# Attention schedule re-cut from key-block steps to single-head units, with row-maxima windows and PSUM use numbering rearranged

A Trainium2 kernel in raw Bass, reviewed for correctness before it was run.

## The reference

~~~python
import numpy as np
import jax
import jax.numpy as jnp
def _softmax(x, axis=-1):
    return jax.nn.softmax(x, axis=axis)
def _gelu(x):
    return jax.nn.gelu(x, approximate=True)
def _silu(x):
    return jax.nn.silu(x)
def _sigmoid(x):
    return jax.nn.sigmoid(x)
def _layernorm(x, axis=-1, eps=1e-05):
    m = jnp.mean(x, axis=axis, keepdims=True)
    v = jnp.var(x, axis=axis, keepdims=True)
    return (x - m) / jnp.sqrt(v + eps)
def _scatter_add(tgt, idx, src, axis=0):
    return tgt.at[idx].add(src)
def _segment_sum(src, seg, n):
    return jax.ops.segment_sum(src, seg, n)
kernel_name = 'mk_flamingo_gated_d1_seqx_r4_e5b247'
def setup_inputs(seed: int=0):
    np.random.seed(seed)
    _w = jnp.asarray
    def _rec_inputs():
        import jax
        import jax.numpy as jnp
        _rk = jax.random.key(seed)
        x = -0.0002928 + 1 * jax.random.normal(jax.random.fold_in(_rk, 1), (8, 512, 256), jnp.float32)
        _lenS = 512 - jax.random.randint(jax.random.fold_in(_rk, 7), (8,), 0, max(1, 512 // 4) + 1, jnp.int32)
        _lenS2 = 512 - jax.random.randint(jax.random.fold_in(_rk, 8), (8,), 0, max(1, 512 // 4) + 1, jnp.int32)
        _ctx_512P = jax.random.normal(jax.random.fold_in(_rk, 11), (8, 16, 128), jnp.float32)
        _ctx_512c = jax.random.dirichlet(jax.random.fold_in(_rk, 511), 0.3 * jnp.ones((16,), jnp.float32), (8, 512))
        _ctx_512t = jnp.einsum('bsk,bkd->bsd', _ctx_512c, _ctx_512P)
        _ctx_512t = _ctx_512t * jax.lax.rsqrt(jnp.mean(jnp.square(_ctx_512t)) + 1e-12) * 0.953939
        ctx_512 = 0.00222621 + 0.99962 * (_ctx_512t + 0.3 * jax.random.normal(jax.random.fold_in(_rk, 611), (8, 512, 128), jnp.float32))
        _g = jax.random.normal(jax.random.fold_in(_rk, 9001), (2, 1), jnp.float32)
        _g = jnp.sign(_g) * jnp.maximum(jnp.abs(_g), 1.0) + (_g == 0) * 1.0
        g_xattn = _g[0]
        g_ffn = _g[1]
        return (x, ctx_512, g_xattn, g_ffn)
    x, ctx_512, g_xattn, g_ffn = _rec_inputs()
    def _L0_xattn_setup():
        import jax, jax.numpy as jnp
        import numpy as np
        B, T, TC, C, CC, H = (2, 512, 128, 256, 128, 16)
        D = C // H
        def _heads(t):
            b, l, _ = t.shape
            return t.reshape(b, l, H, D).transpose(0, 2, 1, 3)
        key = jax.random.key(seed)
        ks = jax.random.split(key, 18)
        w = lambda k, i, o: jax.random.normal(k, (i, o), jnp.float32) / np.sqrt(i).astype(np.float32)
        return {'x': jax.random.normal(ks[0], (B, T, C), jnp.float32), 'cross_input': jax.random.normal(ks[1], (B, TC, CC), jnp.float32), 'Wk': w(ks[2], C, C), 'bk': jnp.zeros((C,), jnp.float32), 'Wq': w(ks[3], C, C), 'bq': jnp.zeros((C,), jnp.float32), 'Wv': w(ks[4], C, C), 'bv': jnp.zeros((C,), jnp.float32), 'Wck': w(ks[5], CC, C), 'bck': jnp.zeros((C,), jnp.float32), 'Wcq': w(ks[6], C, C), 'bcq': jnp.zeros((C,), jnp.float32), 'Wcv': w(ks[7], CC, C), 'bcv': jnp.zeros((C,), jnp.float32), 'Wp': w(ks[8], C, C), 'bp': jnp.zeros((C,), jnp.float32)}
    _L0_xattn_all = _L0_xattn_setup()
    _L0_xattn_in = {k: v for k, v in _L0_xattn_all.items() if k in ('Wk', 'bk', 'Wq', 'bq', 'Wv', 'bv', 'Wck', 'bck', 'Wcq', 'bcq', 'Wcv', 'bcv', 'Wp', 'bp')}
    del _L0_xattn_all
    def _L0_ffn_setup():
        import jax, jax.numpy as jnp
        import numpy as np
        B, S, D_MODEL, D_HIDDEN = (4, 512, 256, 1024)
        def act_quant(x):
            scale = 127.0 / jnp.clip(jnp.max(jnp.abs(x), axis=-1, keepdims=True), 1e-05)
            return jnp.clip(jnp.round(x * scale), -128, 127) / scale
        def weight_quant(w):
            scale = 1.0 / jnp.clip(jnp.mean(jnp.abs(w)), 1e-05)
            return jnp.clip(jnp.round(w * scale), -1, 1) / scale
        def bit_linear(x, w):
            xq = x + jax.lax.stop_gradient(act_quant(x) - x)
            wq = w + jax.lax.stop_gradient(weight_quant(w) - w)
            return jnp.einsum('bsd,hd->bsh', xq, wq)
        def depthwise_conv1d(x_bcl, w, b):
            y = jax.lax.conv_general_dilated(x_bcl, w, window_strides=(1,), padding=[(1, 1)], dimension_numbers=('NCH', 'OIH', 'NCH'), feature_group_count=x_bcl.shape[1])
            return y + b[None, :, None]
        key = jax.random.key(seed)
        ks = jax.random.split(key, 5)
        lim1 = 1.0 / np.sqrt(D_MODEL)
        lim2 = 1.0 / np.sqrt(D_HIDDEN)
        limc = 1.0 / np.sqrt(3.0)
        return {'x': jax.random.normal(ks[0], (B, S, D_MODEL), dtype=jnp.float32), 'w1': jax.random.uniform(ks[1], (D_HIDDEN, D_MODEL), jnp.float32, -lim1, lim1), 'conv_w': jax.random.uniform(ks[2], (D_HIDDEN, 1, 3), jnp.float32, -limc, limc), 'conv_b': jax.random.uniform(ks[3], (D_HIDDEN,), jnp.float32, -limc, limc), 'w2': jax.random.uniform(ks[4], (D_MODEL, D_HIDDEN), jnp.float32, -lim2, lim2)}
    _L0_ffn_all = _L0_ffn_setup()
    _L0_ffn_in = {k: v for k, v in _L0_ffn_all.items() if k in ('w1', 'conv_w', 'conv_b', 'w2')}
    del _L0_ffn_all
    return {'x': x, 'ctx_512': ctx_512, 'g_xattn': g_xattn, 'g_ffn': g_ffn, 'L0_xattn_Wk': _L0_xattn_in['Wk'], 'L0_xattn_bk': _L0_xattn_in['bk'], 'L0_xattn_Wq': _L0_xattn_in['Wq'], 'L0_xattn_bq': _L0_xattn_in['bq'], 'L0_xattn_Wv': _L0_xattn_in['Wv'], 'L0_xattn_bv': _L0_xattn_in['bv'], 'L0_xattn_Wck': _L0_xattn_in['Wck'], 'L0_xattn_bck': _L0_xattn_in['bck'], 'L0_xattn_Wcq': _L0_xattn_in['Wcq'], 'L0_xattn_bcq': _L0_xattn_in['bcq'], 'L0_xattn_Wcv': _L0_xattn_in['Wcv'], 'L0_xattn_bcv': _L0_xattn_in['bcv'], 'L0_xattn_Wp': _L0_xattn_in['Wp'], 'L0_xattn_bp': _L0_xattn_in['bp'], 'L0_ffn_w1': _L0_ffn_in['w1'], 'L0_ffn_conv_w': _L0_ffn_in['conv_w'], 'L0_ffn_conv_b': _L0_ffn_in['conv_b'], 'L0_ffn_w2': _L0_ffn_in['w2']}
def reference(x, ctx_512, g_xattn, g_ffn, L0_xattn_Wk, L0_xattn_bk, L0_xattn_Wq, L0_xattn_bq, L0_xattn_Wv, L0_xattn_bv, L0_xattn_Wck, L0_xattn_bck, L0_xattn_Wcq, L0_xattn_bcq, L0_xattn_Wcv, L0_xattn_bcv, L0_xattn_Wp, L0_xattn_bp, L0_ffn_w1, L0_ffn_conv_w, L0_ffn_conv_b, L0_ffn_w2):
    import jax
    import jax.numpy as jnp
    def _L0_xattn_ref(x, cross_input, Wk, bk, Wq, bq, Wv, bv, Wck, bck, Wcq, bcq, Wcv, bcv, Wp, bp):
        import jax, jax.numpy as jnp
        import numpy as np
        B, T, TC, C, CC, H = (2, 512, 128, 256, 128, 16)
        D = C // H
        def _heads(t):
            b, l, _ = t.shape
            return t.reshape(b, l, H, D).transpose(0, 2, 1, 3)
        scale = np.float32(1.0 / np.sqrt(D))
        q = _heads(x @ Wq + bq)
        k = _heads(x @ Wk + bk)
        v = _heads(x @ Wv + bv)
        att = jnp.einsum('bhqd,bhkd->bhqk', q, k) * scale
        causal = jnp.tril(jnp.ones((T, T), bool))
        att = jnp.where(causal[None, None], att, -jnp.inf)
        y = jnp.einsum('bhqk,bhkd->bhqd', jax.nn.softmax(att, axis=-1), v)
        qc = _heads(x @ Wcq + bcq)
        kc = _heads(cross_input @ Wck + bck)
        vc = _heads(cross_input @ Wcv + bcv)
        attc = jnp.einsum('bhqd,bhkd->bhqk', qc, kc) * scale
        y = y + jnp.einsum('bhqk,bhkd->bhqd', jax.nn.softmax(attc, axis=-1), vc)
        y = y.transpose(0, 2, 1, 3).reshape(x.shape[0], T, C)
        return y @ Wp + bp
    def _L0_ffn_ref(x, w1, conv_w, conv_b, w2):
        import jax, jax.numpy as jnp
        import numpy as np
        B, S, D_MODEL, D_HIDDEN = (4, 512, 256, 1024)
        def act_quant(x):
            scale = 127.0 / jnp.clip(jnp.max(jnp.abs(x), axis=-1, keepdims=True), 1e-05)
            return jnp.clip(jnp.round(x * scale), -128, 127) / scale
        def weight_quant(w):
            scale = 1.0 / jnp.clip(jnp.mean(jnp.abs(w)), 1e-05)
            return jnp.clip(jnp.round(w * scale), -1, 1) / scale
        def bit_linear(x, w):
            xq = x + jax.lax.stop_gradient(act_quant(x) - x)
            wq = w + jax.lax.stop_gradient(weight_quant(w) - w)
            return jnp.einsum('bsd,hd->bsh', xq, wq)
        def depthwise_conv1d(x_bcl, w, b):
            y = jax.lax.conv_general_dilated(x_bcl, w, window_strides=(1,), padding=[(1, 1)], dimension_numbers=('NCH', 'OIH', 'NCH'), feature_group_count=x_bcl.shape[1])
            return y + b[None, :, None]
        h = bit_linear(x, w1)
        h = depthwise_conv1d(h.transpose(0, 2, 1), conv_w, conv_b)
        h = h.transpose(0, 2, 1)
        h = jax.nn.silu(h)
        return bit_linear(h, w2)
    x = x + jnp.tanh(g_xattn[0]) * _L0_xattn_ref(_layernorm(x, axis=-1), ctx_512, L0_xattn_Wk, L0_xattn_bk, L0_xattn_Wq, L0_xattn_bq, L0_xattn_Wv, L0_xattn_bv, L0_xattn_Wck, L0_xattn_bck, L0_xattn_Wcq, L0_xattn_bcq, L0_xattn_Wcv, L0_xattn_bcv, L0_xattn_Wp, L0_xattn_bp)
    x = x + jnp.tanh(g_ffn[0]) * _L0_ffn_ref(_layernorm(x, axis=-1), L0_ffn_w1, L0_ffn_conv_w, L0_ffn_conv_b, L0_ffn_w2)
    return x
_drawn_inputs = setup_inputs
def setup_inputs(seed=0):
    import zlib
    import numpy as np
    out = dict(_drawn_inputs(seed))
    spreads = {'L0_xattn_bk': (0.0, 0.8),
     'L0_xattn_bq': (0.0, 0.766),
     'L0_xattn_bv': (0.0, 0.1),
     'L0_xattn_bck': (0.0, 0.8),
     'L0_xattn_bcq': (0.0, 0.503),
     'L0_xattn_bcv': (0.0, 0.1),
     'L0_xattn_bp': (0.0, 0.1)}
    factors = {}
    for name, (base, spread) in spreads.items():
        noise = np.random.default_rng([zlib.crc32(name.encode()), seed]).standard_normal(out[name].shape)
        drawn = base * np.exp(spread * noise) if base else spread * noise
        out[name] = jnp.asarray(drawn.astype(out[name].dtype))
    for name, factor in factors.items():
        out[name] = (out[name] * factor).astype(out[name].dtype)
    return out
~~~

## The kernel before

This version passed the check below.

Parts that the change does not touch are left out, as marked.

~~~python
from contextlib import ExitStack
import concourse.bass as bass
from concourse import mybir
P = 128
B, T, C = 8, 512, 256
CC = 128
H, D = 16, 16
F = 1024
NT = T // P
CH = C // P
HH = H // CH
G, GH = 4, 4
NF = F // P
PARTS = 6
KR = PARTS * D
KS_ROWS = KR + 2
MASKED = -1.0e37
MAGIC = 12582912.0
QMAX = 127.0
EPS = 1e-5
SCALE = 1.0 / D ** 0.5
NEWTON = 4
ALU = mybir.AluOpType
ACT = mybir.ActivationFunctionType
F32 = mybir.dt.float32
BF16 = mybir.dt.bfloat16
I32 = mybir.dt.int32
AX = mybir.AxisListType
KINDS = ("q", "k", "qc", "kc")
QUERY = {"q": True, "k": False, "qc": True, "kc": False}
FIRST_BLOCKS = {True: (0, 1, 2), False: (2, 1, 0)}
REPEATS = {True: ((0, 48, 32), (0, 80, 16)), False: ((16, 48, 32), (32, 80, 16))}
MAX_BANKS = []
for _typ in range(2):
    for _t in range(NT):
        _n = {0: 4, 1: 2}.get(_t, 1) if _typ == 0 else 1
        MAX_BANKS += [(_typ, _t, _h, _n) for _h in range(0, GH, _n)]
NMAX = len(MAX_BANKS)
NST = 8
MAXES, ST_BANKS, STEPS = G * NMAX, G * NST * GH, G * NST
M1, M2, M3 = 20, 12, 14
M1_NORM, M1_PROJECT, M1_SHIFT = 0, (4, 12), (10, 11, 18, 19)
M2_TURN, M2_YT, M2_PROJECT = 0, 8, 10
M3_ZQT, M3_UNSCALE, M3_TILE, M3_MAX, M3_RESCALE, M3_OUT = 0, 1, 2, 10, 11, 12
SLOTS = 3
def width(step):
    return T if step >= NT else T - P * step
def plan(first, last):
    more = [[[] for _ in range(NST)] for _ in range(G)]
    for n in range(6):
        more[0][n // 2].append(("project", 0, (1, n)))
    for g in range(G):
        more[g][6].append(("turn", 0, (g, 0)))
        if g:
            more[g][1].append(("turn", 0, (g - 1, 1)))
    if not first:
        more[0][0].append(("ffn_norm", -1, ()))
        more[0][3].append(("ffn_in", -1, ()))
        for i in range(NF + 2):
            more[(4 + i) // NST][(4 + i) % NST].append(("ffn_tile", -1, (i,)))
        more[1][6].append(("ffn_max", -1, ()))
        more[1][7].append(("ffn_scale", -1, ()))
        for i in range(NF):
            more[2][i].append(("ffn_quant", -1, (i,)))
        more[3][0].append(("ffn_out", -1, ()))
    if not last:
        more[1][0].append(("load", 1, ()))
        more[1][3].append(("norm", 1, ()))
        more[2][0].append(("norm_turn", 1, ()))
        for n in range(6):
            more[2][n // 2].append(("project", 1, (0, n)))
    more[2][3].append(("residual", 0, ()))
    ahead = [(0, 2, True), (0, 3, False), (1, 0, True), (1, 1, False)]
    if last:
        ahead[2:] = [None, None]
    steps = []
    for g in range(G):
        for s in range(NST):
            steps += more[g][s] + [("attend", 0, (g, s))]
            if ahead[g]:
                off, of, late = ahead[g]
                n = 2 * s - NST if late else s
                cuts = (n, n + 2) if late else (n, n + 1)
                if n >= 0:
                    steps.append(("maxima", off, (of, NMAX * cuts[0] // NST, NMAX * cuts[1] // NST)))
        steps.append(("finish", 0, (g,)))
        if ahead[g]:
            steps.append(("shift", ahead[g][0], (ahead[g][1],)))
    return steps + [("turn", 0, (G - 1, 1)), ("output", 0, ())]
def opening():
    steps = [("load", 0, ()), ("norm", 0, ()), ("norm_turn", 0, ())]
    steps += [("project", 0, (0, n)) for n in range(6)]
    for g in range(G // 2):
        steps += [("maxima", 0, (g, 0, NMAX)), ("shift", 0, (g,))]
    return steps
def closing():
    return ([("ffn_norm", 0, ()), ("ffn_in", 0, ())] + [("ffn_tile", 0, (i,)) for i in range(NF + 2)]
            + [("ffn_max", 0, ()), ("ffn_scale", 0, ())] + [("ffn_quant", 0, (i,)) for i in range(NF)]
            + [("ffn_out", 0, ())])
def run(eng, todo):
    def take(steps, b):
        for name, ahead, args in steps:
            if name in todo:
                todo[name](b + ahead, *args)
    take(opening(), 0)
    take(plan(True, False), 0)
    take(plan(False, False), 1)
    with eng.Fori(2, B - 1) as b:
        take(plan(False, False), b)
    take(plan(False, True), B - 1)
    take(closing(), B - 1)
def wait(eng, sem, count):
    if not (isinstance(count, int) and count <= 0):
        eng.wait_ge(sem, count)
class Chain:
    def __init__(self, eng, sem, per_batch):
        self.eng, self.sem, self.per = eng, sem, per_batch
    def begin(self, b):
        self.base, self.n = b * self.per, 0
    def add(self, ins):
        ins.then_inc(self.sem, 1)
        self.n += 1
    def settle(self):
        self.eng.wait_ge(self.sem, self.base + self.n)
    def link(self, ins):
        self.add(ins)
        self.settle()
    def end(self):
        assert self.n == self.per, self.n
def flamingo_layer(nc, x, ctx_in, g_xattn, g_ffn, Wk, bk, Wq, bq, Wv, bv, Wck, bck, Wcq, bcq, Wcv, bcv,
                   Wp, bp, w1, conv_w, conv_b, w2, out):
    with ExitStack() as stack:
        def sb(name, shape, dt=F32):
            return stack.enter_context(nc.sbuf_tensor(name, shape, dt))
        def ps(name, shape, dt=F32):
            return stack.enter_context(nc.psum_tensor(name, shape, dt))
        def sem(name):
            return stack.enter_context(nc.semaphore(name))
        split_dram = nc.dram_tensor("split_parts", (len(KINDS), 3, C, T), BF16).ap()
        ident = sb("ident", [P, P])
        ident_bf = sb("ident_bf", [P, P], BF16)
        ones = sb("ones", [P, P])
        zero = sb("zero", [P, 1])
        mask_q = sb("mask_q", [P, P], BF16)
        mask_k = sb("mask_k", [P, P], BF16)
        W = {k: sb("w_" + k, [P, 1 if k in ("kc", "vc") else CH, C]) for k in ("q", "k", "qc", "kc", "v", "vc", "p")}
        bias = {k: sb("b_" + k, [P, CH]) for k in KINDS}
# ... lines 148 to 224 left out
        ROOT_STEPS = NT + 10 + 3 * NEWTON
        NORM_CHAIN = ROOT_STEPS
        FFN_CHAIN = ROOT_STEPS + NT + 5 + NT
        MAX_CHAIN = 4
        SETUP_CHAIN = 19
        DMAS_OF_SETUP = 13
# ... lines 231 to 238 left out
        def _(sp):
# ... lines 240 to 247 left out
            for k, v in (("q", bq), ("k", bk), ("qc", bcq), ("kc", bck)):
                sp.dma_start(bias[k][:, :], v.rearrange("(a p) -> p a", p=P), allow_slow_non_contiguous=True).then_inc(weights_in, 16)
            sp.dma_start(conv_taps[:, :, :], conv_w.rearrange("(i p) o c -> p i (o c)", p=P)).then_inc(weights_in, 16)
            sp.dma_start(conv_bias[:, :], conv_b.rearrange("(i p) -> p i", p=P), allow_slow_non_contiguous=True).then_inc(weights_in, 16)
            def load(b):
                wait(sp, m1_full, use1(b - 1, M1_NORM + NT))
                sp.dma_start(x_in[:, :, :], x[b].rearrange("(t p) c -> p t c", p=P)).then_inc(x_loaded, 16)
                sp.dma_start(c_in[:, :, :], ctx_in[b].rearrange("(t p) c -> p t c", p=P)).then_inc(c_loaded, 16)
            def project(b, half, n):
                if n >= len(KINDS):
                    return
# ... lines 259 to 269 left out
                for fr, to, cnt in REPEATS[QUERY[kind]]:
                    sp.dma_start(stacks[kind][to:to + cnt, heads, :],
                                 stacks[kind][fr:fr + cnt, heads, :]).then_inc(stacks_in[half], 16)
            def shift(b, g):
                sp.wait_ge(m1_free, use1(b, M1_SHIFT[g] + 1))
                for n, kind in enumerate(("q", "qc")):
                    for part in range(2):
                        sp.dma_start(stacks[kind][KR + part:KR + part + 1, g * GH:(g + 1) * GH, :],
                                     shifts[n * GH:(n + 1) * GH, part, :]).then_inc(shifts_in[g], 16)
            def residual(b):
                wait(sp, m2_free, use2(b, 0))
                sp.dma_start(x_res[:, :, :], x[b].rearrange("(t p) c -> p t c", p=P)).then_inc(res_loaded, 16)
            def ffn_out(b):
                sp.wait_ge(m3_free, use3(b + 1, 0))
                sp.dma_start(out[b].rearrange("(t p) c -> p t c", p=P), x_mid[:, :, :]).then_inc(out_done, 16)
# ... lines 285 to 287 left out
        def _(pool):
# ... lines 289 to 295 left out
            pool.wait_ge(zeroed, 5)
            for m in (ident, ident_bf):
                pool.affine_select(out=m[:, :], in_=m[:, :], compare_op=ALU.not_equal, fill=1.0, base=0,
                                   pattern=[[-1, P]], channel_multiplier=1).then_inc(const_ready, 1)
            pool.affine_select(out=mask_q[:, :], in_=mask_q[:, :], compare_op=ALU.is_ge, fill=MASKED, base=0,
                               pattern=[[-1, P]], channel_multiplier=1).then_inc(const_ready, 1)
            pool.affine_select(out=mask_k[:, :], in_=mask_k[:, :], compare_op=ALU.is_ge, fill=MASKED, base=0,
                               pattern=[[1, P]], channel_multiplier=-1).then_inc(const_ready, 1)
            pool.wait_ge(setup_chain, SETUP_CHAIN)
            for kind in ("k", "kc"):
                pool.memset(stacks[kind][KR:KS_ROWS, :, :], 1.0).then_inc(ones_rows, 1)
            def project(b, half, n):
                if n >= len(KINDS):
                    return
                nth = b * 2 * len(KINDS) + half * len(KINDS) + n
                pool.wait_ge(m1_free, use1(b, M1_PROJECT[half] + n + 1))
                pool.tensor_tensor(parts[:, n % 2, 1, :], rest[:, n % 2, :], zero[:, :].to_broadcast([P, T]),
                                   ALU.add).then_inc(mid_ready, 1)
                pool.wait_ge(mid_ready, nth + 1)
                pool.tensor_tensor(parts[:, n % 2, 2, :], rest[:, n % 2, :], parts[:, n % 2, 1, :],
                                   ALU.subtract).then_inc(low_ready, 1)
            def residual(b):
                pool.wait_ge(res_loaded, (b + 1) * 16)
                for t in range(NT):
                    pool.tensor_tensor(x_res[:, t, :], x_res[:, t, :], bp_all[:, :], ALU.add).then_inc(res_ready, 1)
            def turn(b, g, typ):
                if typ == 1:
                    pool.wait_ge(m2_free, use2(b, M2_TURN + 2 * g + 2))
                    both = y_self[:, :, g * GH:(g + 1) * GH, :]
                    pool.tensor_tensor(both, both, y_ctx[:, :, :, :], ALU.add).then_inc(y_ready, 1)
            def ffn_quant(b, i):
                if i == 0:
                    pool.wait_ge(m3_free, use3(b, M3_RESCALE + 1))
                wait(pool, hq_ready, b * NF + max(0, i - 1))
                pool.tensor_tensor(scaled[:, i % 2, :], act2[:, i, :], rescale[:, :], ALU.mult).then_inc(scaled_ready, 1)
            run(pool, dict(project=project, residual=residual, turn=turn, ffn_quant=ffn_quant))
        @block.scalar
        def _(act):
            act.wait_ge(rows_in, 16 * 5)
            act.activation(rows[:, 3 * C:3 * C + 2], rows[:, 3 * C:3 * C + 2], ACT.Tanh).then_inc(tanh_done, 1)
            act.wait_ge(weights_in, 16 * DMAS_OF_SETUP)
            def norm_turn(b):
                for t in range(NT):
                    act.wait_ge(m1_full, use1(b, M1_NORM + t + 1))
                    act.activation(xT[:, :, t * P:(t + 1) * P], ps_m1[:, 0:3 * P].rearrange("p (a c) -> p a c", c=P),
                                   ACT.Copy).then_inc(m1_free, 1)
            def project(b, half, n):
                if n < len(KINDS):
                    nth = b * 2 * len(KINDS) + half * len(KINDS) + n
                    act.wait_ge(m1_full, use1(b, M1_PROJECT[half] + n + 1))
                    wait(act, parts_out, (nth - 1) * 16)
                    act.activation(parts[:, n % 2, 0, :], ps_m1[:, :], ACT.Identity,
                                   bias=bias[KINDS[n]][:, half:half + 1]).then_inc(high_ready, 1)
            def shift(b, g):
                act.wait_ge(m1_full, use1(b, M1_SHIFT[g] + 1))
                wait(act, shifts_in[(g - 1) % G], 64 * (b + (1 if g else 0)))
                act.activation(shifts[:, 0, :], ps_m1[0:2 * GH, :], ACT.Copy).then_inc(shift_high, 1)
            def copy_y(b, g, typ):
                act.wait_ge(pv_done, b * STEPS + g * NST + (typ + 1) * NT)
                wait(act, m2_full, use2(b, M2_TURN + 2 * (g - 1) + typ + 1) if g else use2(b - 1, M2_TURN + 2 * (G - 1) + typ + 1))
                act.activation(y_raw[:, typ, :], ps_y[:, :], ACT.Copy).then_inc(y_copied, 1)
            def attend(b, g, s):
                w = width(s)
                step = b * STEPS + g * NST + s
                wait(act, pv_done, step - 1)
                for hh in range(GH):
                    act.wait_ge(st_full, step * GH + hh + 1)
                    act.activation(probs[:, s % 2, hh, 0:w], ps_st[:, hh % 2, 0:w], ACT.Exp,
                                   scale=SCALE).then_inc(probs_ready, 1)
                if s == NT:
                    copy_y(b, g, 0)
            def finish(b, g):
                copy_y(b, g, 1)
            def output(b):
                for n in range(2):
                    act.wait_ge(m2_full, use2(b, M2_YT + n + 1))
                    act.activation(yT[:, :, 2 * n * P:2 * (n + 1) * P], ps_m2[:, :].rearrange("p (a c) -> p a c", a=CH),
                                   ACT.Copy).then_inc(m2_free, 1)
            def ffn_in(b):
                act.wait_ge(m3_full, use3(b, M3_ZQT + 1))
                act.activation(zqT[:, :, :], ps_m3[:, :].bitcast(BF16).rearrange("p (a t) -> p a t", a=CH),
                               ACT.Copy).then_inc(m3_free, 1)
                act.wait_ge(m3_full, use3(b, M3_UNSCALE + 1))
                act.activation(unscale[:, :], ps_m3[:, :], ACT.Copy).then_inc(m3_free, 1)
            def ffn_tile(b, i):
                if i < NF:
                    act.wait_ge(m3_free, use3(b, M3_TILE + i + 1))
                    wait(act, act2_ready, b * NF + max(0, i - SLOTS + 1))
                    act.activation(taps[:, i % SLOTS, :], hid[:, i % 2, 1:T + 1], ACT.Identity,
                                   bias=conv_bias[:, i:i + 1], scale=conv_taps[:, i, 1:2]).then_inc(mid_tap, 1)
                j = i - 1
                if 0 <= j < NF:
                    act.wait_ge(all_taps, b * NF + j + 1)
                    if j == 0:
                        wait(act, m3_full, use3(b, 0))
                    act.activation(act2[:, j, :], taps[:, j % SLOTS, :], ACT.Tanh, scale=0.5).then_inc(tanh_ready, 1)
            def ffn_scale(b):
                act.wait_ge(m3_full, use3(b, M3_RESCALE + 1))
                act.activation(rescale[:, :], ps_m3[:, :], ACT.Copy).then_inc(m3_free, 1)
            run(act, dict(norm_turn=norm_turn, project=project, shift=shift, attend=attend, finish=finish,
                          output=output, ffn_in=ffn_in, ffn_tile=ffn_tile, ffn_scale=ffn_scale))
        @block.vector
        def _(dve):
            setup = Chain(dve, setup_chain, SETUP_CHAIN)
            norming = Chain(dve, norm_chain, NORM_CHAIN)
            ffning = Chain(dve, ffn_chain, FFN_CHAIN)
            rescaling = Chain(dve, max_chain, MAX_CHAIN)
            setup.begin(0)
            setup.add(dve.memset(ps_y[:, :], 0.0))
            dve.wait_ge(setup_mm, 2)
            setup.add(dve.tensor_copy(bv_all[:, :, :], ps_m1[:, :].rearrange("p (a c) -> p a c", a=2)))
            setup.link(dve.tensor_copy(gates[:, :], ps_m2[:, C:C + 2]))
            setup.add(dve.tensor_scalar(bp_all[:, :], ps_m2[:, 0:C], gates[:, 0:1], None, ALU.mult))
            dve.wait_ge(weights_in, 16 * DMAS_OF_SETUP)
            setup.add(dve.tensor_scalar(W["p"][:, :, :], W["p"][:, :, :], gates[:, 0:1], None, ALU.mult))
            dve.wait_ge(w_raw_in, 32)
            for n in range(2):
                setup.link(dve.tensor_reduce(abs_sums[:, n:n + 1], w_raw[n], AX.X, ALU.add, apply_absolute_value=True))
            dve.wait_ge(setup_mm, 3)
            setup.link(dve.tensor_scalar(w_mean[:, :], ps_m3[:, 0:2], 1.0 / (F * C), EPS, ALU.mult, ALU.max))
            setup.link(dve.reciprocal(w_scale[:, :], w_mean[:, :]))
            for n in range(2):
                setup.link(dve.tensor_scalar(w_int[n], w_raw[n], w_scale[:, n:n + 1], MAGIC, ALU.mult, ALU.add))
                setup.link(dve.tensor_scalar(w_int[n], w_int[n], MAGIC, 1.0, ALU.subtract, ALU.min))
                setup.link(dve.tensor_scalar(w_tern[n], w_int[n], -1.0, None, ALU.max))
            setup.link(dve.tensor_scalar(out_factor[:, :], w_mean[:, 1:2], gates[:, 1:2], 0.5 / QMAX, ALU.mult, ALU.mult))
            dve.wait_ge(setup_mm, 7)
# ... lines 423 to 430 left out
            def normalise(chain, src, dst, done):
# ... lines 432 to 451 left out
                for t in range(NT):
                    done(dve.tensor_scalar(dst[:, t, :], src[:, t, :], mean[:, t:t + 1], guess[:, t:t + 1],
                                           ALU.subtract, ALU.mult))
            def norm(b):
                dve.wait_ge(x_loaded, (b + 1) * 16)
                norming.begin(b)
                normalise(norming, x_in, x_in, lambda ins: ins.then_inc(x_normed, 1))
                norming.end()
            def project(b, half, n):
                use = M1_PROJECT[half] + n
                if n < len(KINDS):
                    nth = b * 2 * len(KINDS) + half * len(KINDS) + n
                    dve.wait_ge(high_ready, nth + 1)
                    wait(dve, low_ready, nth - 1)
                    dve.scalar_tensor_tensor(rest[:, n % 2, :], ps_m1[:, :], bias[KINDS[n]][:, half:half + 1],
                                             parts[:, n % 2, 0, :], ALU.add, ALU.subtract).then_inc(m1_free, 1)
                else:
# ... lines 469 to 472 left out
                    dve.tensor_tensor(val[:, typ, :, heads, 0:D],
                                      ps_m1[:, :].rearrange("p (t h d) -> p t h d", t=NT, d=D),
                                      row.unsqueeze(1).to_broadcast([P, NT, HH, D]), ALU.add).then_inc(m1_free, 1)
            def maxima_of(b, g, lo, hi):
                if lo == 0:
                    if g >= 2:
                        wait(dve, m1_full, use1(b, M1_SHIFT[g - 2] + 1))
                    else:
                        wait(dve, m1_full, use1(b - 1, M1_SHIFT[g + 2] + 1))
                for k in range(lo, hi):
                    typ, t, h0, n = MAX_BANKS[k]
                    w = (t + 1) * P if typ == 0 else T
                    dve.wait_ge(max_full, b * MAXES + g * NMAX + k + 1)
                    src = ps_max[:, (g * NMAX + k) % 2, 0:n * w].rearrange("p (h w) -> p h w", h=n)
                    dve.tensor_reduce(maxima[:, g % 2, t, typ * GH + h0:typ * GH + h0 + n], src, AX.X, ALU.max,
                                      negate=True).then_inc(max_done, 1)
            def shift(b, g):
                dve.wait_ge(shift_high, b * G + g + 1)
                dve.tensor_tensor(shifts[:, 1, :], ps_m1[0:2 * GH, :], shifts[:, 0, :], ALU.subtract).then_inc(m1_free, 1)
            def turn(b, g, typ):
                dve.wait_ge(m2_full, use2(b, M2_TURN + 2 * g + typ + 1))
                sums = ps_m2[:, :].rearrange("p (t h d) -> p t h d", t=NT, h=GH)
# ... lines 495 to 498 left out
                else:
                    dst = y_ctx[:, :, :, :]
                    wait(dve, y_ready, b * G + g)
                dve.tensor_tensor(dst, sums[:, :, :, 0:D], y_rec[:, typ, :, :].unsqueeze(3).to_broadcast([P, NT, GH, D]),
                                  ALU.mult).then_inc(m2_free, 1)
            def use_rec(b, g, typ):
                return b * 2 * G + 2 * g + typ + 1
            def output(b):
                dve.wait_ge(res_ready, (b + 1) * NT)
                wait(dve, out_done, b * 16)
                for n in range(2):
                    dve.wait_ge(m2_full, use2(b, M2_PROJECT + n + 1))
                    dve.tensor_tensor(x_mid[:, 2 * n:2 * n + 2, :], ps_m2[:, :].rearrange("p (t c) -> p t c", t=2),
                                      x_res[:, 2 * n:2 * n + 2, :], ALU.add).then_inc(m2_free, 1)
            def ffn_norm(b):
                dve.wait_ge(m2_free, use2(b + 1, 0))
                ffning.begin(b)
# ... lines 516 to 526 left out
                ffning.end()
                dve.tensor_scalar(zq[:, :, :], z[:, :, :], MAGIC, None, ALU.subtract).then_inc(zq_ready, 1)
                for t in range(NT):
                    dve.tensor_scalar(diag[:, t, :], ident[:, :], unsc[:, t:t + 1], None, ALU.mult).then_inc(diag_ready, 1)
            def ffn_tile(b, i):
                if i < NF:
                    dve.wait_ge(m3_full, use3(b, M3_TILE + i + 1))
                    wait(dve, all_taps, b * NF + max(0, i - 1))
                    dve.tensor_tensor(hid[:, i % 2, 1:T + 1], ps_m3[:, :], unscale[:, :], ALU.mult).then_inc(m3_free, 1)
                j = i - 1
# ... lines 537 to 546 left out
                if j == NF - 1:
                    dve.wait_ge(act2_ready, (b + 1) * NF)
                    wait(dve, m3_full, use3(b, 0))
                    for t in range(NT):
                        part = slice(t * P, (t + 1) * P)
                        dve.tensor_reduce(act_max[:, part], act2[:, :, part].rearrange("p i t -> p t i"), AX.X, ALU.max,
                                          apply_absolute_value=True).then_inc(act_max_ready, 1)
            def ffn_max(b):
                dve.wait_ge(m3_full, use3(b, M3_MAX + 1))
                amax, scale, factor = (tok[:, n, :] for n in range(3, 6))
# ... lines 557 to 564 left out
                for t in range(NT):
                    dve.tensor_scalar(diag[:, t, :], ident[:, :], scale[:, t:t + 1], None, ALU.mult).then_inc(rediag_ready, 1)
            def ffn_quant(b, i):
                dve.wait_ge(scaled_ready, b * NF + i + 1)
                dve.tensor_scalar(hq[i], scaled[:, i % 2, :], MAGIC, MAGIC, ALU.add, ALU.subtract).then_inc(hq_ready, 1)
            def ffn_out(b):
                for n in range(2):
                    dve.wait_ge(m3_full, use3(b, M3_OUT + n + 1))
# ... lines 573 to 580 left out
        def _(pe):
            pe.wait_ge(const_ready, 8)
            pe.wait_ge(rows_in, 16 * 5)
            pe.wait_ge(tanh_done, 1)
            pe.matmul(ps_m1[:, :], ones[0:1, :], rows[:, 0:2 * C], start=True, stop=True).then_inc(setup_mm, 1)
            pe.matmul(ps_m2[:, 0:C + 2], ones[0:1, :], rows[:, 2 * C:3 * C + 2], start=True, stop=True).then_inc(setup_mm, 1)
            pe.wait_ge(setup_chain, 7)
            pe.matmul(ps_m3[:, 0:2], ones[:, :], abs_sums[:, :], start=True, stop=True).then_inc(setup_mm, 1)
            pe.wait_ge(setup_chain, 16)
            t1 = w_tern[0].rearrange("p (i n) -> p i n", n=C)
            t2 = w_tern[1].rearrange("p (m n) -> p m n", n=F)
            for a, bank in enumerate((ps_m1[:, :], ps_m2[:, :])):
                for i in range(NF):
                    mm = pe.transpose(bank.bitcast(BF16)[:, i * P:(i + 1) * P], t1[:, i, a * P:(a + 1) * P], ident_bf[:, :])
                mm.then_inc(setup_mm, 1)
            for m, bank in enumerate((ps_m3[:, :], ps_max[:, 0, :])):
                for i in range(NF):
                    mm = pe.transpose(bank.bitcast(BF16)[:, i * P:(i + 1) * P], t2[:, m, i * P:(i + 1) * P], ident_bf[:, :])
                mm.then_inc(setup_mm, 1)
            pe.wait_ge(setup_chain, SETUP_CHAIN)
            pe.wait_ge(weights_in, 16 * DMAS_OF_SETUP)
            pe.wait_ge(ones_rows, 2)
            def norm_turn(b):
                pe.wait_ge(x_normed, (b + 1) * NT)
                pe.wait_ge(c_loaded, (b + 1) * 16)
                for t in range(NT):
                    wait(pe, m1_free, use1(b, M1_NORM + t))
                    for a in range(CH):
                        pe.transpose(ps_m1[:, a * P:(a + 1) * P], x_in[:, t, a * P:(a + 1) * P], ident[:, :])
                    pe.transpose(ps_m1[:, CH * P:(CH + 1) * P], c_in[:, t, :], ident[:, :]).then_inc(m1_full, 1)
            def project(b, half, n):
                pe.wait_ge(m1_free, use1(b, M1_PROJECT[half] + n))
                cols = slice(half * P, (half + 1) * P)
                if n < len(KINDS):
                    w = W[KINDS[n]]
                    srcs = [2] if KINDS[n] == "kc" else [0, 1]
                    for a, src in enumerate(srcs):
                        mm = pe.matmul(ps_m1[:, :], w[:, a, cols], xT[:, src, :], start=(a == 0), stop=(a == len(srcs) - 1))
                else:
                    w, srcs = (W["v"], [0, 1]) if n == len(KINDS) else (W["vc"], [2])
                    for t in range(NT):
                        for a, src in enumerate(srcs):
                            mm = pe.matmul(ps_m1[:, t * P:(t + 1) * P], xT[:, src, t * P:(t + 1) * P], w[:, a, cols],
                                           start=(a == 0), stop=(a == len(srcs) - 1))
                mm.then_inc(m1_full, 1)
            def maxima_of(b, g, lo, hi):
                if g % 2 == 0 and lo == 0:
                    pe.wait_ge(stacks_in[g // 2], (b + 1) * 2 * len(KINDS) * 16)
                for k in range(lo, hi):
                    typ, t, h0, n = MAX_BANKS[k]
                    w = (t + 1) * P if typ == 0 else T
                    nth = g * NMAX + k
                    wait(pe, max_done, b * MAXES + nth - 1)
                    q, key = (stacks["q"], stacks["k"]) if typ == 0 else (stacks["qc"], stacks["kc"])
                    for h in range(n):
                        head = g * GH + h0 + h
                        o = ps_max[:, nth % 2, h * w:(h + 1) * w]
                        mm = pe.matmul(o, q[0:KR, head, t * P:(t + 1) * P], key[0:KR, head, 0:w], start=True, stop=(typ == 1))
                        if typ == 0:
                            mm = pe.matmul(o[:, w - P:w], ident_bf[:, :], mask_q[:, :], start=False, stop=True)
                    mm.then_inc(max_full, 1)
            def shift(b, g):
                pe.wait_ge(max_done, b * MAXES + (g + 1) * NMAX)
                pe.wait_ge(m1_free, use1(b, M1_SHIFT[g]))
                for t in range(NT):
                    mm = pe.transpose(ps_m1[0:2 * GH, t * P:(t + 1) * P], maxima[:, g % 2, t, :], ident[:, :])
                mm.then_inc(m1_full, 1)
            def weigh(b, g, s):
                j, typ = s % NT, s // NT
                w = width(s)
                step = b * STEPS + g * NST + s
                pe.wait_ge(probs_ready, (step + 1) * GH)
                if j == 0:
                    wait(pe, y_copied, b * 2 * G + 2 * g + typ)
                for hh in range(GH):
                    mm = pe.matmul(ps_y[32 * hh:32 * hh + D + 1, T - w:T], val[:, typ, j, g * GH + hh, :],
                                   probs[:, s % 2, hh, 0:w], start=(j == 0), stop=(j == NT - 1), skip_group_check=True)
                mm.then_inc(pv_done, 1)
            def attend(b, g, s):
                j, typ = s % NT, s // NT
                w = width(s)
                if s == 0:
                    pe.wait_ge(shifts_in[g], (b + 1) * 64)
                    pe.wait_ge(m1_free, use1(b, M1_PROJECT[g // 2] + 6))
                q, key = (stacks["q"], stacks["k"]) if typ == 0 else (stacks["qc"], stacks["kc"])
                for hh in range(GH):
                    head = g * GH + hh
                    wait(pe, probs_ready, (b * STEPS + g * NST + s) * GH + hh - 1)
                    o = ps_st[:, hh % 2, 0:w]
                    mm = pe.matmul(o, key[0:KS_ROWS, head, j * P:(j + 1) * P], q[0:KS_ROWS, head, T - w:T],
                                   start=True, stop=(typ == 1))
                    if typ == 0:
                        mm = pe.matmul(o[:, 0:P], ident_bf[:, :], mask_k[:, :], start=False, stop=True)
                    mm.then_inc(st_full, 1)
                if s:
                    weigh(b, g, s - 1)
            def finish(b, g):
                weigh(b, g, NST - 1)
            def turn(b, g, typ):
                pe.wait_ge(y_copied, b * 2 * G + 2 * g + typ + 1)
                wait(pe, m2_free, use2(b, M2_TURN + 2 * g + typ))
                for t in range(NT):
                    mm = pe.transpose(ps_m2[:, t * P:(t + 1) * P], y_raw[:, typ, t * P:(t + 1) * P], ident[:, :])
                mm.then_inc(m2_full, 1)
            def output(b):
                pe.wait_ge(y_ready, (b + 1) * G)
                y = y_self[:, :, :, :].rearrange("p t h d -> p t (h d)")
                for n in range(2):
                    pe.wait_ge(m2_free, use2(b, M2_YT + n))
                    for a in range(CH):
                        for tt in range(2):
                            mm = pe.transpose(ps_m2[:, (2 * a + tt) * P:(2 * a + tt + 1) * P],
                                              y[:, 2 * n + tt, a * P:(a + 1) * P], ident[:, :])
                    mm.then_inc(m2_full, 1)
                for n in range(2):
                    pe.wait_ge(m2_free, use2(b, M2_PROJECT + n))
                    for tt in range(2):
                        t = 2 * n + tt
                        for a in range(CH):
                            mm = pe.matmul(ps_m2[:, tt * C:(tt + 1) * C], yT[:, a, t * P:(t + 1) * P], W["p"][:, a, :],
                                           start=(a == 0), stop=(a == CH - 1))
                    mm.then_inc(m2_full, 1)
            def ffn_in(b):
                pe.wait_ge(zq_ready, b + 1)
                wait(pe, m3_free, use3(b, M3_ZQT))
                bank = ps_m3[:, :].bitcast(BF16)
                for a in range(CH):
                    for t in range(NT):
                        mm = pe.transpose(bank[:, a * T + t * P:a * T + (t + 1) * P], zq[:, t, a * P:(a + 1) * P], ident_bf[:, :])
                mm.then_inc(m3_full, 1)
                pe.wait_ge(diag_ready, (b + 1) * NT)
                pe.wait_ge(m3_free, use3(b, M3_UNSCALE))
                pe.matmul(ps_m3[:, :], ones[:, :], diag[:, :, :].rearrange("p t c -> p (t c)"), start=True, stop=True).then_inc(m3_full, 1)
            def ffn_tile(b, i):
                if i >= NF:
                    return
                pe.wait_ge(m3_free, use3(b, M3_TILE + i))
                for a in range(CH):
                    mm = pe.matmul(ps_m3[:, :], w1T[:, a, i * P:(i + 1) * P], zqT[:, a, :], start=(a == 0), stop=(a == CH - 1))
                mm.then_inc(m3_full, 1)
            def ffn_max(b):
                pe.wait_ge(act_max_ready, (b + 1) * NT)
                pe.wait_ge(m3_free, use3(b, M3_MAX))
                for t in range(NT):
                    mm = pe.transpose(ps_m3[:, t * P:(t + 1) * P], act_max[:, t * P:(t + 1) * P], ident[:, :])
                mm.then_inc(m3_full, 1)
            def ffn_scale(b):
                pe.wait_ge(rediag_ready, (b + 1) * NT)
                pe.wait_ge(m3_free, use3(b, M3_RESCALE))
                pe.matmul(ps_m3[:, :], ones[:, :], diag[:, :, :].rearrange("p t c -> p (t c)"), start=True, stop=True).then_inc(m3_full, 1)
            def ffn_out(b):
                pe.wait_ge(hq_ready, (b + 1) * NF)
                for n in range(2):
# ... lines 734 to 743 left out
_INS = ["x", "ctx_512", "g_xattn", "g_ffn", "L0_xattn_Wk", "L0_xattn_bk", "L0_xattn_Wq", "L0_xattn_bq",
# ... lines 745 to 747 left out
_OUTS = [((B, T, C), "float32")]
def kernel(**inputs):
# ... lines 750 to 755 left out
    for name in _INS:
        a = _np.ascontiguousarray(inputs[name])
        arrays[f"in_{name}_dram"] = a
        args.append(nc.dram_tensor(f"in_{name}_dram", a.shape, _mybir.dt.from_np(a.dtype), kind="ExternalInput").ap())
    for i, (shape, dtype) in enumerate(_OUTS):
        dt = _mybir.dt.from_np(_np.dtype(dtype))
        args.append(nc.dram_tensor(f"out_{i}_dram", shape, dt, kind="ExternalOutput").ap())
# ... lines 763 to 766 left out
~~~

## The change

The change schedules each batch as 128 units, one head of one key block each, instead of 32 steps of four heads. Projections, FFN tiles, turns and row-maximum banks can then be spread more evenly between the attention matmuls and exponentials. The maxima of each head group get a window of units. Group 1's window straddles the batch boundary, so its first part runs late in the previous batch, or in `opening()` for batch 0. The `ps_m1` use numbers are reassigned to match the new order of projections and shifts.

~~~diff
--- before.py
+++ after.py
@@ -38,61 +38,67 @@
 NMAX = len(MAX_BANKS)
 NST = 8
 MAXES, ST_BANKS, STEPS = G * NMAX, G * NST * GH, G * NST
 M1, M2, M3 = 20, 12, 14
-M1_NORM, M1_PROJECT, M1_SHIFT = 0, (4, 12), (10, 11, 18, 19)
+M1_NORM, M1_PROJECT, M1_SHIFT = 0, (4, 11), (10, 17, 18, 19)
 M2_TURN, M2_YT, M2_PROJECT = 0, 8, 10
 M3_ZQT, M3_UNSCALE, M3_TILE, M3_MAX, M3_RESCALE, M3_OUT = 0, 1, 2, 10, 11, 12
 SLOTS = 3
 def width(step):
     return T if step >= NT else T - P * step
+UNITS = NST * GH
+MAX_WINDOWS = ((1, 0, -20, 9), (2, 0, 18, 42), (3, 0, 42, 63), (0, 1, 84, 108))
+def maxima_at(unit):
+    out = []
+    for g, ahead, lo, hi in MAX_WINDOWS + tuple((g, a + 1, lo + G * UNITS, hi + G * UNITS) for g, a, lo, hi in MAX_WINDOWS[:1]):
+        if lo <= unit < hi:
+            cuts = [NMAX * (unit - lo + n) // (hi - lo) for n in (0, 1)]
+            out.append((g, ahead, *cuts))
+    return out
 def plan(first, last):
-    more = [[[] for _ in range(NST)] for _ in range(G)]
+    more = [[] for _ in range(G * UNITS)]
+    def put(unit, name, ahead, *args):
+        more[unit].append((name, ahead, args))
     for n in range(6):
-        more[0][n // 2].append(("project", 0, (1, n)))
+        put(2 * n, "project", 0, 1, n)
     for g in range(G):
-        more[g][6].append(("turn", 0, (g, 0)))
+        put(g * UNITS + 22, "turn", 0, g, 0)
         if g:
-            more[g][1].append(("turn", 0, (g - 1, 1)))
+            put(g * UNITS + 5, "turn", 0, g - 1, 1)
+    put(2 * UNITS + 14, "residual", 0)
     if not first:
-        more[0][0].append(("ffn_norm", -1, ()))
-        more[0][3].append(("ffn_in", -1, ()))
+        put(0, "ffn_norm", -1)
+        put(14, "ffn_in", -1)
         for i in range(NF + 2):
-            more[(4 + i) // NST][(4 + i) % NST].append(("ffn_tile", -1, (i,)))
-        more[1][6].append(("ffn_max", -1, ()))
-        more[1][7].append(("ffn_scale", -1, ()))
+            put(20 + 4 * i, "ffn_tile", -1, i)
+        put(60, "ffn_max", -1)
+        put(66, "ffn_scale", -1)
         for i in range(NF):
-            more[2][i].append(("ffn_quant", -1, (i,)))
-        more[3][0].append(("ffn_out", -1, ()))
+            put(70 + 2 * i, "ffn_quant", -1, i)
+        put(90, "ffn_out", -1)
     if not last:
-        more[1][0].append(("load", 1, ()))
-        more[1][3].append(("norm", 1, ()))
-        more[2][0].append(("norm_turn", 1, ()))
+        put(UNITS, "load", 1)
+        put(UNITS + 24, "norm", 1)
+        put(2 * UNITS, "norm_turn", 1)
         for n in range(6):
-            more[2][n // 2].append(("project", 1, (0, n)))
-    more[2][3].append(("residual", 0, ()))
-    ahead = [(0, 2, True), (0, 3, False), (1, 0, True), (1, 1, False)]
-    if last:
-        ahead[2:] = [None, None]
+            put(2 * UNITS + 2 + 2 * n, "project", 1, 0, n)
     steps = []
-    for g in range(G):
-        for s in range(NST):
-            steps += more[g][s] + [("attend", 0, (g, s))]
-            if ahead[g]:
-                off, of, late = ahead[g]
-                n = 2 * s - NST if late else s
-                cuts = (n, n + 2) if late else (n, n + 1)
-                if n >= 0:
-                    steps.append(("maxima", off, (of, NMAX * cuts[0] // NST, NMAX * cuts[1] // NST)))
-        steps.append(("finish", 0, (g,)))
-        if ahead[g]:
-            steps.append(("shift", ahead[g][0], (ahead[g][1],)))
+    for unit in range(G * UNITS):
+        g, s, hh = unit // UNITS, unit % UNITS // GH, unit % GH
+        steps += more[unit] + [("attend", 0, (g, s, hh))]
+        for gm, ahead, lo, hi in maxima_at(unit):
+            if not (last and ahead):
+                steps.append(("maxima", ahead, (gm, lo, hi)))
+                if hi == NMAX:
+                    steps.append(("shift", ahead, (gm,)))
+        if unit % UNITS == UNITS - 1:
+            steps.append(("finish", 0, (g,)))
     return steps + [("turn", 0, (G - 1, 1)), ("output", 0, ())]
 def opening():
     steps = [("load", 0, ()), ("norm", 0, ()), ("norm_turn", 0, ())]
     steps += [("project", 0, (0, n)) for n in range(6)]
-    for g in range(G // 2):
-        steps += [("maxima", 0, (g, 0, NMAX)), ("shift", 0, (g,))]
+    g, _, lo, hi = MAX_WINDOWS[0]
+    steps += [("maxima", 0, (0, 0, NMAX)), ("shift", 0, (0,)), ("maxima", 0, (g, 0, NMAX * -lo // (hi - lo)))]
     return steps
 def closing():
     return ([("ffn_norm", 0, ()), ("ffn_in", 0, ())] + [("ffn_tile", 0, (i,)) for i in range(NF + 2)]
             + [("ffn_max", 0, ()), ("ffn_scale", 0, ())] + [("ffn_quant", 0, (i,)) for i in range(NF)]
@@ -353,17 +359,17 @@
             def copy_y(b, g, typ):
                 act.wait_ge(pv_done, b * STEPS + g * NST + (typ + 1) * NT)
                 wait(act, m2_full, use2(b, M2_TURN + 2 * (g - 1) + typ + 1) if g else use2(b - 1, M2_TURN + 2 * (G - 1) + typ + 1))
                 act.activation(y_raw[:, typ, :], ps_y[:, :], ACT.Copy).then_inc(y_copied, 1)
-            def attend(b, g, s):
+            def attend(b, g, s, hh):
                 w = width(s)
                 step = b * STEPS + g * NST + s
-                wait(act, pv_done, step - 1)
-                for hh in range(GH):
-                    act.wait_ge(st_full, step * GH + hh + 1)
-                    act.activation(probs[:, s % 2, hh, 0:w], ps_st[:, hh % 2, 0:w], ACT.Exp,
-                                   scale=SCALE).then_inc(probs_ready, 1)
-                if s == NT:
+                if hh == 0:
+                    wait(act, pv_done, step - 1)
+                act.wait_ge(st_full, step * GH + hh + 1)
+                act.activation(probs[:, s % 2, hh, 0:w], ps_st[:, hh % 2, 0:w], ACT.Exp,
+                               scale=SCALE).then_inc(probs_ready, 1)
+                if (s, hh) == (NT, GH - 1):
                     copy_y(b, g, 0)
             def finish(b, g):
                 copy_y(b, g, 1)
             def output(b):
@@ -655,25 +661,24 @@
                 for hh in range(GH):
                     mm = pe.matmul(ps_y[32 * hh:32 * hh + D + 1, T - w:T], val[:, typ, j, g * GH + hh, :],
                                    probs[:, s % 2, hh, 0:w], start=(j == 0), stop=(j == NT - 1), skip_group_check=True)
                 mm.then_inc(pv_done, 1)
-            def attend(b, g, s):
+            def attend(b, g, s, hh):
                 j, typ = s % NT, s // NT
                 w = width(s)
-                if s == 0:
+                if s == hh == 0:
                     pe.wait_ge(shifts_in[g], (b + 1) * 64)
                     pe.wait_ge(m1_free, use1(b, M1_PROJECT[g // 2] + 6))
                 q, key = (stacks["q"], stacks["k"]) if typ == 0 else (stacks["qc"], stacks["kc"])
-                for hh in range(GH):
-                    head = g * GH + hh
-                    wait(pe, probs_ready, (b * STEPS + g * NST + s) * GH + hh - 1)
-                    o = ps_st[:, hh % 2, 0:w]
-                    mm = pe.matmul(o, key[0:KS_ROWS, head, j * P:(j + 1) * P], q[0:KS_ROWS, head, T - w:T],
-                                   start=True, stop=(typ == 1))
-                    if typ == 0:
-                        mm = pe.matmul(o[:, 0:P], ident_bf[:, :], mask_k[:, :], start=False, stop=True)
-                    mm.then_inc(st_full, 1)
-                if s:
+                head = g * GH + hh
+                wait(pe, probs_ready, (b * STEPS + g * NST + s) * GH + hh - 1)
+                o = ps_st[:, hh % 2, 0:w]
+                mm = pe.matmul(o, key[0:KS_ROWS, head, j * P:(j + 1) * P], q[0:KS_ROWS, head, T - w:T],
+                               start=True, stop=(typ == 1))
+                if typ == 0:
+                    mm = pe.matmul(o[:, 0:P], ident_bf[:, :], mask_k[:, :], start=False, stop=True)
+                mm.then_inc(st_full, 1)
+                if s and hh == GH - 1:
                     weigh(b, g, s - 1)
             def finish(b, g):
                 weigh(b, g, NST - 1)
             def turn(b, g, typ):
~~~

## The check

The check is the build for the chip, then a run in the instruction-level simulator with its race detector on. The run must end, and the outputs must be finite and agree with the reference within bounds. The ways it can end:

A. it passes
B. a data race: two accesses to the same memory (SBUF, PSUM or DRAM) that nothing orders, a PSUM bank conflict among them
C. a semaphore race: a wait that different increments can meet, or an increment or clear that is not ordered with a wait and can change what the wait sees
D. deadlock or hang: instructions wait on each other for ever, whether the build finds the cycle, the simulator stops, or the run times out
E. NaN or inf turns up in an output or on the way
F. wrong values: finite, but they differ from the reference by more than the check allows
G. a read of memory that was never written or still holds another tile's data, or an access out of bounds
H. the build refuses the kernel: no space, an operand or instruction that the hardware rules do not allow, or a check of the builder such as low-precision accumulation
I. the chip stops the program with an error

## The review, before the run

Every engine walks the same step list in order. `ps_m1` is handed round by numbered uses, so the numbers must rise in list order.

**`ps_m1` order (least trust).** The new numbers are norm 0–3, `project` half 0 at 4–9, shift 0 at 10, `project` half 1 at 11–16, and shifts 1, 2, 3 at 17, 18, 19. Half 1 is placed by `put(2 * n, "project", 0, 1, n)`, which gives units 0, 2, 4, 6, 8 and 10. Group 1's window is `(1, 0, -20, 9)`, so its last unit is 8. There `cuts` is `[27*28//29, 27*29//29]` = `[26, 27]`. `hi == NMAX` holds, and `shift(b, 1)` is appended right after that unit's `attend`.

So the list has `project(1,4)` (use 15) at unit 8, then `shift(1)` (use 17), and only at unit 10 `project(1,5)` (use 16). Uses 16 and 17 are swapped against the list.

In batch 0 the PE reaches `shift` and executes `pe.wait_ge(m1_free, use1(b, M1_SHIFT[g]))`, a wait for 17. The uses issued by then are 4 norm turns, 6 half-0 projections, shift 0 and 5 half-1 projections, 16 in all. Each yields exactly one `m1_free` increment, from ACT in `norm_turn` and from DVE in `project` and `shift`. The count stops at 16. The 17th increment needs `project(1,5)`, which is behind the wait in the PE's own stream.

The definition of `use1` is among the omitted lines. The first `norm_turn` wait must pass with no increments, and each use's full and free waits differ by one, so a constant offset cannot hide this.

The other engines cannot release it. ACT's `shift` waits for `m1_full` 18, SP's for `m1_free` 18, and DVE's for `shift_high`, which ACT never raises. The PE issues no further attention matmul.

**Other `ps_m1` uses.** Shift 2 at unit 41, shift 3 at 62, next `norm_turn` at 64, half 0 at 66–76 and shift 0 at 107 are in rising order.

**Maxima counts.** `NMAX` is 11 + 16 = 27. Opening does 27·20//29 = 18 banks of group 1. Unit 0 resumes at 18, and units 108–127 do 0–18 for the next batch. Each window reaches 27 only in its last unit, so there is one shift per group. Empty cuts such as (0, 0) only repeat satisfied waits.

**`maxima` buffer.** Slots alternate by `g % 2`. DVE waits for the transpose of the shift two groups back before refilling, so the slot is safe.

**`probs`, `ps_st`, `ps_y`.** The PE still waits for `probs_ready` up to `hh - 1` before refilling a score bank. ACT takes `pv_done` once at `hh == 0`, which covers the whole step. `weigh` still runs once per step, at `hh == GH - 1`. `copy_y(b, g, 0)` follows unit 19 of the group, and the weigh it needs is issued on the PE in that unit. `turn` at unit 22 comes after it.

**`ps_m2` and `ps_m3`.** Turns stay in order at offsets 22 and 5. FFN runs in order: `ffn_in` 14, tiles 20–56, max 60, scale 66, quant 70–84, out 90.

**`stacks`.** Half 1 writes heads 8–15 while group 1's maxima read heads 4–7, so they are disjoint. Group 2's maxima start at unit 18 behind the `stacks_in` wait. Half 0 of the next batch is rewritten after unit 64, when groups 0 and 1 are finished.

**Shapes, dtypes, numerics.** Operands of the matmuls and activations are unchanged. No new tile or instruction form appears, so the build has no new reason to refuse.

The stall comes at unit 8 of the first batch, before any output is written. Nothing earlier looks unordered.

Chances: A 3%, B 2%, C 1%, D 92%, E 0.5%, F 0.5%, G 0.5%, H 0.3%, I 0.2%.

Forecast: D.

## The result

The version deadlocked.

~~~text
DeadlockException: Deadlock detected!
simulate(): machine quiescent with 54 timeline(s) still parked — deadlock:
  core 0 I-1003: parked on SemWait { wait: SyncWait { sync_type: semaphore, id: 113, ant_name: Some("m1_full"), wait_mode: sem_ge_imm, wait_value: Some(18), wait_reg: None }, receive_overhead_ns: 4 }
  core 0 I-152: parked on SemWait { wait: SyncWait { sync_type: semaphore, id: 114, ant_name: Some("m1_free"), wait_mode: sem_ge_imm, wait_value: Some(18), wait_reg: None }, receive_overhead_ns: 0 }
  core 0 I-3337: parked on SemWait { wait: SyncWait { sync_type: semaphore, id: 129, ant_name: Some("shift_high"), wait_mode: sem_ge_imm, wait_value: Some(2), wait_reg: None }, receive_overhead_ns: 7 }
  core 0 I-3339: parked on DeviceAcquire { device: Engine { engine: DVE, component: WAIT_STAGE }, role: OTHER, parts: DeviceParts { mask: 65535, mode: 0 } }
  core 0 I-3341: parked on DeviceAcquire { device: Engine { engine: DVE, component: WAIT_STAGE }, role: OTHER, parts: DeviceParts { mask: 65535, mode: 0 } }
  core 0 I-6054: parked on DeviceAcquire { device: Engine { engine: PE, component: WAIT_STAGE }, role: OTHER, parts: DeviceParts { mask: 65535, mode: 0 } }
  core 0 I-6054: parked on SemWait { wait: SyncWait { sync_type: semaphore, id: 114, ant_name: Some("m1_free"), wait_mode: sem_ge_imm, wait_value: Some(17), wait_reg: None }, receive_overhead_ns: 29 }
  core 0 I-6055: parked on DeviceAcquire { device: Engine { engine: PE, component: WAIT_STAGE }, role: OTHER, parts: DeviceParts { mask: 65535, mode: 0 } }
  core 0 I-6056: parked on DeviceAcquire { device: Engine { engine: PE, component: WAIT_STAGE }, role: OTHER, parts: DeviceParts { mask: 65535, mode: 0 } }
  core 0 I-6057: parked on DeviceAcquire { device: Engine { engine: PE, component: WAIT_STAGE }, role: OTHER, parts: DeviceParts { mask: 65535, mode: 0 } }
  core 0 I-6059: parked on DeviceAcquire { device: Engine { engine: PE, component: WAIT_STAGE }, role: OTHER, parts: DeviceParts { mask: 65535, mode: 0 } }
  core 0 I-6060: parked on DeviceAcquire { device: Engine { engine: PE, component: WAIT_STAGE }, role: OTHER, parts: DeviceParts { mask: 65535, mode: 0 } }
  core 0 I-6062: parked on DeviceAcquire { device: Engine { engine: PE, component: WAIT_STAGE }, role: OTHER, parts: DeviceParts { mask: 65535, mode: 0 } }
  core 0 I-6063: parked on DeviceAcquire { device: Engine { engine: PE, component: WAIT_STAGE }, role: OTHER, parts: DeviceParts { mask: 65535, mode: 0 } }
  core 0 I-6068: parked on DeviceAcquire { device: Engi
~~~

## The repair

A later version passed the same check. Against the failing version:

~~~diff
--- before.py
+++ after.py
@@ -40,19 +40,19 @@
 MAXES, ST_BANKS, STEPS = G * NMAX, G * NST * GH, G * NST
 M1, M2, M3 = 20, 12, 14
 M1_NORM, M1_PROJECT, M1_SHIFT = 0, (4, 11), (10, 17, 18, 19)
 M2_TURN, M2_YT, M2_PROJECT = 0, 8, 10
 M3_ZQT, M3_UNSCALE, M3_TILE, M3_MAX, M3_RESCALE, M3_OUT = 0, 1, 2, 10, 11, 12
 SLOTS = 3
 def width(step):
     return T if step >= NT else T - P * step
 UNITS = NST * GH
-MAX_WINDOWS = ((1, 0, -20, 9), (2, 0, 18, 42), (3, 0, 42, 63), (0, 1, 84, 108))
+MAX_WINDOWS = ((1, 0, -20, 12), (2, 0, 18, 42), (3, 0, 42, 63), (0, 1, 84, 108))
 def maxima_at(unit):
     out = []
     for g, ahead, lo, hi in MAX_WINDOWS + tuple((g, a + 1, lo + G * UNITS, hi + G * UNITS) for g, a, lo, hi in MAX_WINDOWS[:1]):
         if lo <= unit < hi:
             cuts = [NMAX * (unit - lo + n) // (hi - lo) for n in (0, 1)]
             out.append((g, ahead, *cuts))
     return out
 def plan(first, last):
     more = [[] for _ in range(G * UNITS)]
~~~

## Why

**The fault.** `ps_m1` passes between engines by numbered uses. Before issuing use k, the PE waits until `m1_free` has counted the k uses before it. This works only if the step list meets the uses in rising order, because every engine walks that one list in order.

The change sets the numbers with `M1_NORM, M1_PROJECT, M1_SHIFT = 0, (4, 11), (10, 17, 18, 19)`. Half 1 of `project` therefore owns uses 11 to 16, and the shift of group 1 owns use 17.

The list positions come from two other places:

- `put(2 * n, "project", 0, 1, n)` puts the six projections of half 1 at units 0, 2, 4, 6, 8 and 10.
- The window `(1, 0, -20, 9)` ends at unit 8. There `cuts` is [27·28//29, 27·29//29] = [26, 27], so `hi == NMAX` holds and `shift` of group 1 is appended.

The list therefore has use 15 at unit 8, then use 17 at the end of unit 8, and use 16 only at unit 10.

**How the message comes about.** In code order on the PE, the waiter comes first. It is `pe.wait_ge(m1_free, use1(b, M1_SHIFT[g]))` in `shift`, with value 17. Behind it, in the same stream, stands `project` for half 1, n = 5.

Before the wait the PE has issued 4 norm turns, 6 projections of half 0, shift 0 and 5 projections of half 1. That is 16 uses, with one `m1_free` increment each. The 17th increment is the DVE add that answers the projection of unit 10, and the PE cannot reach that projection.

The message shows the PE's I-6054 parked on `m1_free` with `wait_value: Some(17)`. The other semaphore waits in the printed part fit the same call, group 1 of batch 0:

- `m1_full` at 18 is the wait in ACT's `shift`.
- `m1_free` at 18 is the wait in SP's `shift`.
- `shift_high` at 2 is DVE's `b * G + g + 1` with b = 0 and g = 1.

All three wait for something that follows from the PE's transposes, so none can release it. One `WAIT_STAGE` entry names I-6054 itself again; the other complete ones have higher instruction numbers and fit later instructions queued behind on DVE and PE.

**The repair.** It has one line: the window of group 1 becomes `(1, 0, -20, 12)`. The window now has 32 units and its last is unit 11. `shift` of group 1 follows the `attend` of unit 11, and `project(1, 5)` has already run at unit 10. Uses 15, 16 and 17 then appear in rising order, and the wait for 17 can be met.

This cures the cause. No wait or increment was removed, and the order of the list now agrees with the numbers.

The same tuple sets how the banks are split. `opening()` now does 27·20//32 = 16 banks of group 1 instead of 18, and unit 0 resumes at 16. The copy for the next batch gets the bounds 108 and 140, of which a batch has units 108 to 127. These follow from the constant and play no part in lifting the deadlock.

**What is not settled.** By the list, an end of 11 would also do, since within unit 10 the projection is placed before the shift. That was not run. The definition of `use1` is in the lines left out, but the printed values 17 and 18 match use numbers with no offset in batch 0. The message does not print the current semaphore values; 16 is counted from the code. The list it prints is also cut off.

## On a chip

The kernel would hang on a chip too: the PE would wait for an increment that can only follow from a projection later in its own stream, and the run would end in a timeout. This rests on the order of the code, and on the Trainium skill's "Debugging Trainium Hangs", which lists an unsatisfiable set of semaphore waits among the causes of hangs; no chip run is shown.

## The review in hindsight

The review was right, and it named the very wait that the tool then reported. The deciding step was to turn both placements into unit numbers and compare them with the use numbers: "So the list has `project(1,4)` (use 15) at unit 8, then `shift(1)` (use 17), and only at unit 10 `project(1,5)` (use 16)."

It then counted 16 possible increments against a wait for 17 and checked that no other engine could supply the missing one. The values it gave for ACT and SP, 18 on `m1_full` and 18 on `m1_free`, are the ones printed. It also allowed for the omitted `use1` by arguing that a constant offset could not hide the swap. No real flaw shows.

## What to carry to other kernels

When a buffer is handed round by fixed use numbers, list every use in the order the schedule emits it and check that the numbers rise without a gap. Do this again after any change to the schedule, because here the numbers sat in one line of constants and the positions in a window bound and a `put` formula, and nothing compared them. A single swapped pair is enough: if an engine waits for a count whose last increment depends on an instruction later in its own stream, it stops for good.
